# Second layernorm and residual add of the last two batch units moved to the Pool engine, with the hand-over into the FFN phase reordered on the other engines

A Trainium2 kernel in raw Bass, reviewed for correctness before it was run.

## The reference

~~~python
import numpy as np
import jax
import jax.numpy as jnp
def _softmax(x, axis=-1):
    return jax.nn.softmax(x, axis=axis)
def _gelu(x):
    return jax.nn.gelu(x, approximate=True)
def _silu(x):
    return jax.nn.silu(x)
def _sigmoid(x):
    return jax.nn.sigmoid(x)
def _layernorm(x, axis=-1, eps=1e-05):
    m = jnp.mean(x, axis=axis, keepdims=True)
    v = jnp.var(x, axis=axis, keepdims=True)
    return (x - m) / jnp.sqrt(v + eps)
def _scatter_add(tgt, idx, src, axis=0):
    return tgt.at[idx].add(src)
def _segment_sum(src, seg, n):
    return jax.ops.segment_sum(src, seg, n)
kernel_name = 'mk_sandwich_d1_jaxref_r8_332a55'
def setup_inputs(seed: int=0):
    np.random.seed(seed)
    _w = jnp.asarray
    def _L0_attn_setup():
        import jax, jax.numpy as jnp
        import numpy as np
        B, L, H, N2 = (8, 256, 128, 32)
        def s4_kernel(log_dt, C_re, C_im, log_A_re, A_im, L):
            dt = jnp.exp(log_dt)
            C = C_re + 1j * C_im
            A = -jnp.exp(log_A_re) + 1j * A_im
            dtA = A * dt[:, None]
            Ck = C * (jnp.exp(dtA) - 1.0) / A
            K = jnp.exp(dtA[:, :, None] * jnp.arange(L, dtype=jnp.float32))
            return 2.0 * jnp.einsum('hn,hnl->hl', Ck, K).real
        key = jax.random.key(seed)
        ks = jax.random.split(key, 8)
        return {'x': jax.random.normal(ks[0], (B, L, H), dtype=jnp.float32), 'log_dt': jax.random.uniform(ks[1], (H,), dtype=jnp.float32) * (np.log(0.1) - np.log(0.001)) + np.log(0.001), 'C_re': jax.random.normal(ks[2], (H, N2), dtype=jnp.float32), 'C_im': jax.random.normal(ks[3], (H, N2), dtype=jnp.float32), 'log_A_re': jax.random.normal(ks[4], (H, N2), dtype=jnp.float32), 'A_im': jnp.ones((H, N2), dtype=jnp.float32), 'D': jax.random.normal(ks[5], (H,), dtype=jnp.float32), 'W': jax.random.normal(ks[6], (2 * H, H), dtype=jnp.float32) * (1.0 / np.sqrt(H)), 'b': jax.random.normal(ks[7], (2 * H,), dtype=jnp.float32) * 0.01}
    _L0_attn_in = _L0_attn_setup()
    def _L0_ffn_setup():
        import jax, jax.numpy as jnp
        import numpy as np
        DIM = 128
        HIDDEN = 384
        SCALE = 1.0 / 127.0
        def _dequant(w_int, dtype):
            return w_int.astype(dtype) * jnp.asarray(SCALE, dtype)
        key = jax.random.key(seed)
        k_x, k_g, k_u, k_d = jax.random.split(key, 4)
        x = jax.random.normal(k_x, (4, 256, DIM), dtype=jnp.float32)
        w_gate = jax.random.randint(k_g, (HIDDEN, DIM), -127, 128, dtype=jnp.int32)
        w_up = jax.random.randint(k_u, (HIDDEN, DIM), -127, 128, dtype=jnp.int32)
        w_down = jax.random.randint(k_d, (DIM, HIDDEN), -127, 128, dtype=jnp.int32)
        return {'x': x, 'w_gate': w_gate, 'w_up': w_up, 'w_down': w_down}
    _L0_ffn_in = _L0_ffn_setup()
    _d = {'L0_attn_x': _L0_attn_in['x'], 'L0_attn_log_dt': _L0_attn_in['log_dt'], 'L0_attn_C_re': _L0_attn_in['C_re'], 'L0_attn_C_im': _L0_attn_in['C_im'], 'L0_attn_log_A_re': _L0_attn_in['log_A_re'], 'L0_attn_A_im': _L0_attn_in['A_im'], 'L0_attn_D': _L0_attn_in['D'], 'L0_attn_W': _L0_attn_in['W'], 'L0_attn_b': _L0_attn_in['b'], 'L0_ffn_w_gate': _L0_ffn_in['w_gate'], 'L0_ffn_w_up': _L0_ffn_in['w_up'], 'L0_ffn_w_down': _L0_ffn_in['w_down']}
    _x0 = _d['L0_attn_x']
    _d['L0_attn_x'] = jax.random.normal(jax.random.fold_in(jax.random.key(seed), 1), (8, 512, 128), dtype=_x0.dtype)
    del _x0
    return _d
def reference(L0_attn_x, L0_attn_log_dt, L0_attn_C_re, L0_attn_C_im, L0_attn_log_A_re, L0_attn_A_im, L0_attn_D, L0_attn_W, L0_attn_b, L0_ffn_w_gate, L0_ffn_w_up, L0_ffn_w_down):
    def _L0_attn_ref(x, log_dt, C_re, C_im, log_A_re, A_im, D, W, b):
        import jax, jax.numpy as jnp
        import numpy as np
        B, L, H, N2 = (8, 256, 128, 32)
        def s4_kernel(log_dt, C_re, C_im, log_A_re, A_im, L):
            dt = jnp.exp(log_dt)
            C = C_re + 1j * C_im
            A = -jnp.exp(log_A_re) + 1j * A_im
            dtA = A * dt[:, None]
            Ck = C * (jnp.exp(dtA) - 1.0) / A
            K = jnp.exp(dtA[:, :, None] * jnp.arange(L, dtype=jnp.float32))
            return 2.0 * jnp.einsum('hn,hnl->hl', Ck, K).real
        Lx = x.shape[1]
        k = s4_kernel(log_dt, C_re, C_im, log_A_re, A_im, Lx)
        xt = jnp.transpose(x, (0, 2, 1))
        n = 2 * Lx
        y = jnp.fft.irfft(jnp.fft.rfft(xt, n=n) * jnp.fft.rfft(k, n=n), n=n)[..., :Lx]
        y = y + xt * D[:, None]
        y = jax.nn.gelu(y, approximate=False)
        z = jnp.einsum('oh,bhl->bol', W, y) + b[None, :, None]
        a, g = jnp.split(z, 2, axis=1)
        y = a * jax.nn.sigmoid(g)
        return jnp.transpose(y, (0, 2, 1)) + x
    def _L0_ffn_ref(x, w_gate, w_up, w_down):
        import jax, jax.numpy as jnp
        import numpy as np
        DIM = 128
        HIDDEN = 384
        SCALE = 1.0 / 127.0
        def _dequant(w_int, dtype):
            return w_int.astype(dtype) * jnp.asarray(SCALE, dtype)
        wg = _dequant(w_gate, x.dtype)
        wu = _dequant(w_up, x.dtype)
        wd = _dequant(w_down, x.dtype)
        gate = jnp.einsum('bsd,hd->bsh', x, wg)
        up = jnp.einsum('bsd,hd->bsh', x, wu)
        h = jax.nn.silu(gate) * up
        return jnp.einsum('bsh,dh->bsd', h, wd)
    x = L0_attn_x
    x = x + _layernorm(_L0_attn_ref(_layernorm(x, axis=-1), L0_attn_log_dt, L0_attn_C_re, L0_attn_C_im, L0_attn_log_A_re, L0_attn_A_im, L0_attn_D, L0_attn_W, L0_attn_b), axis=-1)
    x = x + _layernorm(_L0_ffn_ref(_layernorm(x, axis=-1), L0_ffn_w_gate, L0_ffn_w_up, L0_ffn_w_down), axis=-1)
    return x
_drawn_inputs = setup_inputs
def setup_inputs(seed=0):
    import zlib
    import numpy as np
    out = dict(_drawn_inputs(seed))
    spreads = {'L0_attn_A_im': (1.0, 0.2)}
    factors = {'L0_attn_b': 8.0}
    for name, (base, spread) in spreads.items():
        noise = np.random.default_rng([zlib.crc32(name.encode()), seed]).standard_normal(out[name].shape)
        drawn = base * np.exp(spread * noise) if base else spread * noise
        out[name] = jnp.asarray(drawn.astype(out[name].dtype))
    for name, factor in factors.items():
        out[name] = (out[name] * factor).astype(out[name].dtype)
    return out
~~~

## The kernel before

This version passed the check below.

Parts that the change does not touch are left out, as marked.

~~~python
from contextlib import ExitStack
import numpy as np
import concourse.bass as bass
from concourse import mybir
B, L, H, N2 = 8, 512, 128, 32
HID = 384
P = 128
M = L // 2
MT = M // P
F = L
FT = F // P
T = L // P
J = HID // P
HQ = H // 2
NR = 32
NA = L // NR
NA1 = NA + 1
PAIR = 2
EPS = 1e-5
SCALE = 1.0 / 127.0
ROUND = 1.5 * 2.0**23
TWO_PI = 6.283185
UNIT = T * H
# ... lines 24 to 27 left out
ALU = mybir.AluOpType
ACT = mybir.ActivationFunctionType
def shape_constants():
# ... lines 31 to 41 left out
    gen = np.concatenate([np.tile(powers, (P, 1)), np.where(is_re, 0.25, 0.0), *signs, np.full((P, 1), np.pi / 2)], axis=1)
    out = {"fwd": fwd, "inv": inv, "rot": rot, "gen": gen, "ident": np.eye(P), "parts3": np.eye(3)}
    return {k: np.ascontiguousarray(v, dtype=np.float32) for k, v in out.items()}
def build(nc, d):
    es = ExitStack()
    with es:
        def sb(name, shape, dt=F32):
            return es.enter_context(nc.sbuf_tensor(name, shape, dt))
        def sem(name):
            return es.enter_context(nc.semaphore(name))
        x_tok = sb("x_tok", [P, B, T, H])
        u_tok = sb("u_tok", [P, B, T, H])
        fold = sb("fold", [P, 2, MT, B, H])
# ... lines 55 to 77 left out
        mv = sb("mv", [P, 2, PAIR * T, 2])
        rs = sb("rs", [P, 2, PAIR * T])
        nb = sb("nb", [P, 2, PAIR * T])
        st3 = sb("st3", [P, 2, T, 6])
        mv3 = sb("mv3", [P, 2, T, 2])
# ... lines 83 to 88 left out
        GA, GB = HQ * NA1, HQ * NR
# ... lines 90 to 96 left out
        th = pool_a[:, 4 * L:6 * L].rearrange("p (s t h) -> p s t h", s=2, t=T)
        tbuf = pool_a[:, 6 * L:9 * L].rearrange("p (s t h) -> p s t h", s=3, t=T)
        odd = pool_a[:, 9 * L:10 * L].rearrange("p (s m) -> p s m", s=2)
        pool_b = sb("pool_b", [P, 3 * GB])
# ... lines 101 to 115 left out
        bank = [es.enter_context(nc.psum_tensor(f"bank{i}", [P, 512], F32)) for i in range(8)]
# ... lines 117 to 187 left out
        step2 = sem("step2")
        rs2 = sem("rs2")
        w2_done = sem("w2_done")
        x1_done = sem("x1_done")
        bn3 = sem("bn3")
        mv3_s = sem("mv3_s")
# ... lines 194 to 212 left out
        PH = NA1 + NR
        def rows(ap, n):
            return ap.unsqueeze(1).to_broadcast([P, n, ap.shape[1]])
        def cols(ap, n):
            return ap.unsqueeze(2).to_broadcast([P, ap.shape[1], n])
        def seq(ap, b):
            return ap[:, bass.ds(b, 1), :, :].rearrange("p a t h -> p (a t) h")
        def tile_of(ap, b, t):
# ... lines 221 to 223 left out
        def fold_pair(tt, j, done):
            b = slice(PAIR * j, PAIR * j + PAIR)
            for mt in range(MT):
                for c, op in ((0, ALU.add), (1, ALU.subtract)):
                    last = tt(fold[:, c, mt, b, :], u_tok[:, b, MT + mt, :], u_tok[:, b, mt, :], op)
            last.then_inc(done, 1)
        GATE, UP = (0, 1), (6, 2, 7)
        def turn_bank(i, s):
            return bank[6 + s] if isinstance(i, int) and i < 2 else bank[3]
        def out_tile(i, s, t):
            b = bank[3] if isinstance(i, int) and i == B - 1 and t >= T // 2 else bank[4 + s]
            return b[:, H * t:H * t + H]
        def t_slot(i, s):
            return {B - 2: 2, B - 1: 0}.get(i, s) if isinstance(i, int) else s
        def past(i, n):
# ... lines 239 to 245 left out
        def _(sp):
            sp.dma_start(ssm[:], d["ssm"].rearrange("p (k h) -> p k h", k=5)).then_inc(ssm_in, 16)
            xd = d["x"].rearrange("b (t p) h -> p b t h", p=P)
            def load_x(j):
                for b in range(PAIR * j, PAIR * j + PAIR):
                    sp.dma_start(x_tok[:, b], xd[:, b]).then_inc(x_in[j], 16)
            load_x(0)
            sp.dma_start(gen[:], d["gen"]).then_inc(gen_in, 16)
# ... lines 254 to 266 left out
            with sp.Fori(0, B - 1) as i:
                sp.wait_ge(o_done, i + 1)
                sp.dma_start(od[:, bass.ds(i, 1)], x_tok[:, bass.ds(i, 1)]).then_inc(stored, 16)
            for k in range(2):
                sp.wait_ge(o_done, B + k)
                half = slice(T // 2 * k, T // 2 * (k + 1))
                sp.dma_start(od[:, B - 1, half], x_tok[:, B - 1, half]).then_inc(stored, 16)
            sp.wait_ge(stored, 16 * (B + 1))
        @block.gpsimd
        def _(pool):
            tt = nc.gpsimd.tensor_tensor
            nc.gpsimd.memset(half_neg[:], -0.5).then_inc(setup_p, 1)
            nc.gpsimd.memset(eps_t[:], EPS).then_inc(setup_p, 1)
            nc.gpsimd.memset(zero_t[:], 0.0).then_inc(setup_p, 1)
            nc.gpsimd.memset(ones3[:], 1.0).then_inc(setup_p, 1)
            nc.gpsimd.memset(p_mat, 0.0).then_inc(g_zero, 1)
            pool.wait_ge(setup_p, 4)
            def rstd(n, mean_var, rs_, nb_, step, done):
                k = rs_.shape[1]
                tt(rs_, mean_var[:, :, 1], eps_t[:, 0:k], ALU.add).then_inc(step, 1)
                pool.wait_ge(step, 3 * n + 1)
                tt(rs_, rs_, half_neg[:, 0:k], ALU.pow).then_inc(step, 1)
# ... lines 289 to 292 left out
            def ln1_rstd(j):
                pool.wait_ge(ln1_mv, j + 1)
                if j >= 2:
                    pool.wait_ge(u_ready, j - 1)
                rstd(j, mv[:, j % 2], rs[:, j % 2], nb[:, j % 2], ln1_step, ln1_rs)
            def ln1_fold(j):
                pool.wait_ge(u_ready, j + 1)
                fold_pair(nc.gpsimd.tensor_tensor, j, fold_ready)
            sm = [small[:, k] for k in range(19)]
            g_, w_, cr, ci = sm[0], ssm[:, 1], ssm[:, 2], ssm[:, 3]
# ... lines 303 to 312 left out
            s_wait()
            s_op(sm[12], sm[6], sm[7], ALU.add)
            s_op(sm[8], cr, g_, ALU.mult)
            s_op(sm[9], ci, w_, ALU.mult)
# ... lines 317 to 319 left out
            s_op(sm[14], sm[9], sm[8], ALU.subtract)
            s_op(sm[15], sm[10], sm[11], ALU.add)
            s_wait()
            ln1_rstd(0)
# ... lines 324 to 338 left out
            s_wait()
            nc.gpsimd.tensor_scalar(sm[4], sm[4], -1.0, None, ALU.add).then_inc(g_sm, 1)
            count[0] += 1
            s_wait()
# ... lines 343 to 346 left out
            s_wait()
            tt(sm[16], sm[6], sm[7], ALU.add).then_inc(g_ck, 1)
            tt(sm[17], sm[8], sm[9], ALU.subtract).then_inc(g_ck, 1)
            pool.wait_ge(g_mag_b, 1)
            pool.wait_ge(g_sin_b, 1)
            tt(b_mat, mag_b.rearrange("p (h r) -> p h r", h=HQ), k_b.rearrange("p (h r) -> p h r", h=HQ), ALU.mult).then_inc(g_b, 1)
            ln1_rstd(3)
            pool.wait_ge(ffn_w, 1)
            pool.wait_ge(ffn_wh, 1)
            tt(wl[:], w_ffn[:, 0:2 * HID], wh[:].bitcast(F32), ALU.subtract).then_inc(ffn_wl, 1)
            ln1_fold(3)
            def product(i, s):
                pool.wait_ge(k_ready, 2)
                if past(i, 2):
                    pool.wait_ge(eo_done, i - 1)
                else:
                    pool.wait_ge(fwd_out, FT)
                if past(i, 1):
                    pool.wait_ge(im_done, i)
                tt(term_p[:, 0], spectrum(0, i), kspec[:, 1], ALU.mult).then_inc(terms_p, 1)
                tt(term_p[:, 1], spectrum(1, i), kspec[:, 0], ALU.mult).then_inc(terms_p, 1)
                pool.wait_ge(terms_p, 2 * i + 2)
                tt(yspec[:, s, 1], term_p[:, 0], term_p[:, 1], ALU.add).then_inc(im_done, 1)
            def rstd2(i, s):
                pool.wait_ge(mv2_s, i + 1)
                if isinstance(i, int) and i >= B - 2:
                    pool.wait_ge(w2_done, i - 1)
                rstd(i, mv[:, s, 0:T], rs[:, s, 0:T], nb[:, s, 0:T], step2, rs2)
            def rstd3(i, s):
                pool.wait_ge(mv3_s, i + 1)
                rstd(i, mv3[:, s], rs3[:, s], nb3[:, s], step3, rs3_s)
            def rstd4(i, s, tiles=range(T), late=0):
                pool.wait_ge(mv4, i + 1 + late)
                k = slice(tiles[0], tiles[-1] + 1)
                rstd(i + late, mv[:, s, k], rs[:, s, k], nb[:, s, k], step4, rs4)
            product(0, 0)
            product(1, 1)
            pool.wait_ge(fwd_out, 2 * FT)
            product(2, 0)
            def step(i, s):
                rstd2(i - 2, s)
                product(i + 2, s)
            product(3, 1)
            pool.wait_ge(fwd_out, FT * (B // PAIR))
            pool.wait_ge(u_ready, B // PAIR)
            unit_steps(pool, 2, B - 2, step)
            rstd3(0, 0)
            rstd3(1, 1)
            rstd2(B - 4, 0)
            rstd2(B - 3, 1)
            rstd3(2, 0)
            rstd2(B - 2, 0)
            rstd2(B - 1, 1)
            def ffn_step(i, s):
                rstd3(i + 2, s)
                rstd4(i - 1, 1 - s)
            ffn_step(1, 1)
            unit_steps(pool, 2, B - 2, ffn_step)
            rstd4(B - 3, 1)
            rstd4(B - 2, 0)
            rstd4(B - 1, 1, (0, 1))
            rstd4(B - 1, 1, (2, 3), late=1)
        @block.scalar
        def _(act):
            a = nc.scalar.activation
            act.wait_ge(ssm_in, 16)
            a(small[:, 0], ssm[:, 0], ACT.Exp).then_inc(g_exp, 1)
            a(small[:, 1], ssm[:, 4], ACT.Exp).then_inc(g_exp, 1)
            act.wait_ge(g_arg_a, 1)
            a(mag_a, mag_a, ACT.Exp).then_inc(g_mag_a, 1)
            def normalise(src, dst, rs_, nb_, done):
                n = rs_.shape[1]
                for t in range(n):
                    last = a(dst(t), src(t), ACT.Identity, scale=rs_[:, t:t + 1], bias=nb_[:, t:t + 1])
                last.then_inc(done, 1)
            def load_tables(f):
                a(unread[:, 0:1], eps_t[:, 0:1], f)
            def ln1_norm(j):
                act.wait_ge(ln1_rs, j + 1)
                n = PAIR * T if j else T
                normalise(lambda n: tile_of(x_tok, PAIR * j + n // T, n % T), lambda n: tile_of(u_tok, PAIR * j + n // T, n % T),
                          rs[:, j % 2, 0:n], nb[:, j % 2, 0:n], u_ready)
            def evacuate(j, lo=0, hi=FT):
                for ft in range(lo, hi):
                    act.wait_ge(fwd_done, FT * j + ft + 1)
                    a(spec[:, :, ft, PAIR * j:PAIR * j + PAIR, :], bank[ft][:].rearrange("p (c b h) -> p c b h", c=2, b=PAIR),
                      ACT.Copy).then_inc(fwd_out, 1)
            ln1_norm(0)
            ln1_norm(1)
            act.wait_ge(gen_in, 16)
            act.wait_ge(g_tb, 1)
            a(t_b, t_b, ACT.Identity, bias=gen[:, PH:PH + 1]).then_inc(g_tb_phase, 1)
            act.wait_ge(g_arg_b, 1)
            a(mag_b, mag_b, ACT.Exp).then_inc(g_mag_b, 1)
            evacuate(0, 0, 3)
            load_tables(ACT.Sin)
            act.wait_ge(g_fa, 2)
            a(k_a[:, 0], k_a[:, 0], ACT.Sin, scale=TWO_PI).then_inc(g_sin_a, 1)
            a(k_a[:, 1], k_a[:, 1], ACT.Sin, scale=-TWO_PI, bias=gen[:, PH + 4:PH + 5]).then_inc(g_sin_a, 1)
            evacuate(0, 3)
            ln1_norm(2)
            evacuate(1, 0, 1)
            act.wait_ge(g_fb, 1)
            a(k_b, k_b, ACT.Sin, scale=TWO_PI).then_inc(g_sin_b, 1)
            act.wait_ge(misc_in, 96)
            a(w_out[:, 0:H], w_out[:, 0:H], ACT.Copy, scale=0.5).then_inc(w_half, 1)
            act.wait_ge(ffn_in, 16)
            evacuate(1, 1)
# ... lines 455 to 479 left out
            def tanh(i, s):
# ... lines 481 to 486 left out
                last.then_inc(tanh_done, 1)
            def norm2(i, s):
                act.wait_ge(rs2, i + 1)
                k = t_slot(i, s)
                normalise(lambda t: tbuf[:, k, t], lambda t: tbuf[:, k, t], rs[:, s, 0:T], nb[:, s, 0:T], w2_done)
            def norm3(i, s):
                act.wait_ge(rs3_s, i + 1)
                if past(i, 2):
                    act.wait_ge(vt_done, i - 1)
                normalise(lambda t: tile_of(x_tok, i, t), lambda t: vbuf[:, s, t], rs3[:, s], nb3[:, s], v_done)
            def norm4(i, s, tiles=range(T), late=0):
                act.wait_ge(rs4, i + 1 + late)
                k = slice(tiles[0], tiles[-1] + 1)
                normalise(lambda t: out_tile(i, s, tiles[t]), lambda t: tbuf[:, 1 - s, tiles[t]], rs[:, s, k], nb[:, s, k], w4_done)
            def v_high(i, s):
                act.wait_ge(vt_done, i + 1)
                if past(i, 2):
                    act.wait_ge(gu_done, J * i - J)
                a(vh[:, s], turn_bank(i, s)[:], ACT.Copy).then_inc(vh_done, 1)
            def silu(i, s, j):
                n = J * i + j
                r = (J * s + j) % 2
                act.wait_ge(gu_done, n + 1)
                if past(n, 2):
                    act.wait_ge(h_done, n - 1)
                a(sg[:, r], bank[GATE[r]][:], ACT.Silu).then_inc(silu_done, 1)
            def step(i, s, older=True):
                odd_copy(i, s)
                gelu(i, s)
                tanh(i - 1, 1 - s)
                if older:
                    norm2(i - 2, s)
            odd_copy(0, 0)
            gelu(0, 0)
            evacuate(3, 2)
            step(1, 1, older=False)
            unit_steps(act, 2, B - 2, step)
            odd_copy(B - 2, 0)
            gelu(B - 2, 0)
            tanh(B - 3, 1)
            odd_copy(B - 1, 1)
            norm3(0, 0)
            gelu(B - 1, 1)
            tanh(B - 2, 0)
            v_high(0, 0)
            load_tables(ACT.Silu)
            norm3(1, 1)
            silu(0, 0, 0)
            v_high(1, 1)
            norm2(B - 4, 0)
            silu(0, 0, 1)
            tanh(B - 1, 1)
            silu(0, 0, 2)
            norm3(2, 0)
            def ffn_step(i, s, more=2):
                silu(i, s, 0)
                silu(i, s, 1)
                if more >= 1:
                    v_high(i + 1, 1 - s)
                norm4(i - 2, s)
                if more >= 2:
                    norm3(i + 2, s)
                silu(i, s, 2)
            silu(1, 1, 0)
            norm2(B - 3, 1)
            silu(1, 1, 1)
            v_high(2, 0)
            norm2(B - 2, 0)
            norm3(3, 1)
            silu(1, 1, 2)
            norm2(B - 1, 1)
            unit_steps(act, 2, B - 2, ffn_step)
            ffn_step(B - 2, 0, more=1)
            ffn_step(B - 1, 1, more=0)
            norm4(B - 2, 0)
            norm4(B - 1, 1, (0, 1))
            norm4(B - 1, 1, (2, 3), late=1)
        @block.vector
        def _(dve):
            tt, ts, stt = nc.vector.tensor_tensor, nc.vector.tensor_scalar, nc.vector.scalar_tensor_tensor
            def moments(n, src, st_, mv_, bn, done):
                k = st_.shape[1]
                for t in range(k):
                    nc.vector.bn_stats(st_[:, t, :], src(t)).then_inc(bn, 1)
                dve.wait_ge(bn, n + k)
                nc.vector.memset(held[:], 0.0)
                for t in range(k):
                    last = nc.vector.bn_aggr(mv_[:, t, :], st_[:, t, :])
                last.then_inc(done, 1)
            def ln1_moments(j):
                dve.wait_ge(x_in[j], 16 * PAIR)
                if j >= 2:
                    dve.wait_ge(ln1_rs, j - 1)
                moments(PAIR * T * j, lambda n: tile_of(x_tok, PAIR * j + n // T, n % T), st[:, j % 2], mv[:, j % 2], ln1_bn, ln1_mv)
            dve.wait_ge(g_exp, 2)
            stt(small[:, 2], small[:, 0], -1.0, small[:, 1], ALU.mult, ALU.mult).then_inc(g_rate, 1)
            stt(small[:, 3], ssm[:, 1], float(1 / (2 * np.pi)), small[:, 1], ALU.mult, ALU.mult).then_inc(g_rate, 1)
            ln1_moments(0)
            dve.wait_ge(g_rate, 2)
            dve.wait_ge(gen_in, 16)
            dve.wait_ge(g_sm, 3)
            nc.vector.reciprocal(small[:, 13], small[:, 12]).then_inc(g_recip, 1)
            tt(mag_a, cols(small[:, 2, :], NA1), rows(pow_a, HQ), ALU.mult).then_inc(g_arg_a, 1)
            ln1_moments(1)
            dve.wait_ge(ln1_rs, 1)
            for t in range(T):
                last = ts(u_tok[:, 1, t], x_tok[:, 1, t], rs[:, 0, T + t:T + t + 1], nb[:, 0, T + t:T + t + 1], ALU.mult, ALU.add)
            last.then_inc(u1_ready, 1)
            dve.wait_ge(u1_ready, 1)
            dve.wait_ge(u_ready, 1)
            fold_pair(tt, 0, fold_v)
            tt(t_b.rearrange("p (h r) -> p h r", h=HQ), cols(small[:, 3, :], NR), rows(pow_b, HQ), ALU.mult).then_inc(g_tb, 1)
            ln1_moments(2)
            tt(t_a.rearrange("p (h k) -> p h k", h=HQ), cols(small[:, 3, :], NA1), rows(pow_a, HQ), ALU.mult).then_inc(g_ta, 1)
            dve.wait_ge(g_ta, 1)
            ts(k_a[:, 1], t_a, ROUND, -ROUND, ALU.add, ALU.add).then_inc(g_ka, 1)
            dve.wait_ge(g_ka, 1)
            tt(k_a[:, 0], t_a, k_a[:, 1], ALU.subtract).then_inc(g_fa, 1)
            dve.wait_ge(g_fa, 1)
            stt(k_a[:, 1], k_a[:, 0], -1.0, k_a[:, 0], ALU.mult, ALU.max).then_inc(g_fa, 1)
            dve.wait_ge(g_tb_phase, 1)
            ts(k_b, t_b, ROUND, -ROUND, ALU.add, ALU.add).then_inc(g_kb, 1)
            dve.wait_ge(g_kb, 1)
            tt(k_b, t_b, k_b, ALU.subtract).then_inc(g_fb, 1)
# ... lines 611 to 620 left out
            dve.wait_ge(g_uv, 4)
            stt(small[:, 10], small[:, 17], gen[:, PH + 3:PH + 4], small[:, 8], ALU.mult, ALU.add).then_inc(g_uv, 1)
            stt(small[:, 11], small[:, 17], gen[:, PH + 2:PH + 3], small[:, 9], ALU.mult, ALU.add).then_inc(g_uv, 1)
            dve.wait_ge(g_uv, 6)
            for v, c in ((1, 10), (0, 11)):
# ... lines 626 to 628 left out
            for q in range(2):
                pp = slice(64 * q, 64 * q + 64)
                tt(p_mat[pp, :, NA * q:NA * q + NA], sin_a[pp, 0, :, 0:NA], sin_a[pp, 1, :, 0:NA], ALU.add).then_inc(g_pp, 1)
            ln1_moments(3)
            dve.wait_ge(misc_in, 96)
# ... lines 634 to 651 left out
            kqv = kq.rearrange("p (r q a) -> p q a r", r=NR, q=2)
            tt(kq[:, 0:2 * NA:NA], kq[:, 0:2 * NA:NA], d_col[:], ALU.add).then_inc(kd_added, 1)
            dve.wait_ge(kd_added, 1)
            for q in range(2):
                high = kqv[:, q, NA // 2:NA, :]
                low = kqv[:, q, 0:NA // 2, :][:, ::-1, ::-1]
                for c, op in ((0, ALU.add), (1, ALU.subtract)):
                    tt(kfold[:, c, q].rearrange("p (a r) -> p a r", r=NR), high, low, op).then_inc(k_folded, 1)
            b_op(tt(bias_w[:, 1], bias_w[:, 0], bias_b[:, 1], ALU.subtract))
            b_op(ts(bias_w[:, 2], bias3[:], parts3[:, 0:1], None, ALU.mult))
            b_op(stt(bias_w[:, 3], bias_w[:, 0], parts3[:, 1:2], bias_w[:, 2], ALU.mult, ALU.add))
            b_op(stt(bias_w[:, 2], bias_w[:, 1], parts3[:, 2:3], bias_w[:, 3], ALU.mult, ALU.add))
            nc.vector.tensor_copy(bias_b[:, 2], bias_w[:, 2]).then_inc(bias_ready, 1)
            dve.wait_ge(kf_done, 1)
# ... lines 666 to 668 left out
            for c, k in ((0, 2), (1, 0)):
                dve.wait_ge(kr_turned, c + 1)
                for ft in range(FT):
                    last = stt(kspec[:, c, ft], bank[7][:, H * ft:H * ft + H], rot[:, k, ft:ft + 1], kspec[:, c, ft],
                               ALU.mult, ALU.add)
                last.then_inc(k_ready, 1)
            def product(i, s):
# ... lines 676 to 684 left out
            def unfold(i, s):
                dve.wait_ge(odd_out, i + 1)
                if past(i, 2):
                    dve.wait_ge(gelu_done, i - 1)
                tt(ypre[:, s, M:L], bank[s][:, 0:M], odd[:, s], ALU.add)
                tt(ypre[:, s, 0:M], bank[s][:, 0:M], odd[:, s], ALU.subtract).then_inc(y_done, 1)
            def gated(i, s):
                dve.wait_ge(tanh_done, i + 1)
                if isinstance(i, int) and i == B - 1:
                    dve.wait_ge(x1_done, B - 3)
                elif past(i, 2) and not (isinstance(i, int) and i == B - 2):
                    dve.wait_ge(x1_done, i - 1)
                for k in range(2):
                    a_ = bank[2 + 2 * s + k][:].rearrange("p (t o) -> p t o", t=2)[:, :, 0:H]
                    last = stt(tbuf[:, t_slot(i, s), 2 * k:2 * k + 2, :], th[:, s, 2 * k:2 * k + 2, :], 1.0, a_, ALU.add, ALU.mult)
                last.then_inc(t_done, 1)
            def add_u(i, s):
                dve.wait_ge(t_done, i + 1)
                tt(tbuf[:, t_slot(i, s)], tbuf[:, t_slot(i, s)], seq(u_tok, i), ALU.add).then_inc(tu_done, 1)
            def moments2(i, s):
                dve.wait_ge(tu_done, i + 1)
                if isinstance(i, int) and i >= B - 2:
                    dve.wait_ge(rs2, i - 1)
                moments(T * i, lambda t: tbuf[:, t_slot(i, s), t], st[:, s, 0:T], mv[:, s, 0:T], bn2, mv2_s)
            def add_x(i, s):
                dve.wait_ge(w2_done, i + 1)
                tt(seq(x_tok, i), seq(x_tok, i), tbuf[:, t_slot(i, s)], ALU.add).then_inc(x1_done, 1)
            def moments3(i, s):
                dve.wait_ge(x1_done, i + 1)
                moments(T * i, lambda t: tile_of(x_tok, i, t), st3[:, s], mv3[:, s], bn3, mv3_s)
            def v_low(i, s):
                dve.wait_ge(vh_done, i + 1)
# ... lines 717 to 728 left out
            def add_out(i, s, tiles=range(T), late=0):
                dve.wait_ge(w4_done, i + 1 + late)
                k = slice(tiles[0], tiles[-1] + 1)
                tt(seq(x_tok, i)[:, k], seq(x_tok, i)[:, k], tbuf[:, 1 - s, k], ALU.add).then_inc(o_done, 1)
            def step(i, s, older=True):
                unfold(i, s)
                product(i + 2, s)
                gated(i - 1, 1 - s)
                add_u(i - 1, 1 - s)
                moments2(i - 1, 1 - s)
                if older:
                    add_x(i - 2, s)
            product(0, 0)
            product(1, 1)
            unfold(0, 0)
            dve.wait_ge(fwd_out, 2 * FT)
            product(2, 0)
            step(1, 1, older=False)
            dve.wait_ge(fwd_out, FT * (B // PAIR))
            unit_steps(dve, 2, B - 2, step)
            moments3(0, 0)
            unfold(B - 2, 0)
            moments3(1, 1)
            gated(B - 3, 1)
            add_u(B - 3, 1)
            unfold(B - 1, 1)
            moments2(B - 3, 1)
            gated(B - 2, 0)
            v_low(0, 0)
            add_u(B - 2, 0)
            moments3(2, 0)
            moments2(B - 2, 0)
            hidden(0, 0, 0)
            v_low(1, 1)
            add_x(B - 4, 0)
            hidden(0, 0, 1)
            gated(B - 1, 1)
            add_u(B - 1, 1)
            hidden(0, 0, 2)
            moments2(B - 1, 1)
            def ffn_step(i, s, more=2):
                hidden(i, s, 0)
                if more >= 2:
                    moments3(i + 2, s)
                hidden(i, s, 1)
                if more >= 1:
                    v_low(i + 1, 1 - s)
                add_out(i - 2, s)
                moments4(i - 1, 1 - s)
                hidden(i, s, 2)
            hidden(1, 1, 0)
            moments3(3, 1)
            add_x(B - 3, 1)
            hidden(1, 1, 1)
            v_low(2, 0)
            add_x(B - 2, 0)
            moments4(0, 0)
            hidden(1, 1, 2)
            add_x(B - 1, 1)
            unit_steps(dve, 2, B - 2, ffn_step)
            ffn_step(B - 2, 0, more=1)
            ffn_step(B - 1, 1, more=0)
            moments4(B - 1, 1, (0, 1))
            add_out(B - 2, 0)
            moments4(B - 1, 1, (2, 3), late=1)
            add_out(B - 1, 1, (0, 1))
            add_out(B - 1, 1, (2, 3), late=1)
        @block.tensor
        def _(pe):
            mm = nc.tensor.matmul
            pe.wait_ge(fwd_in, 16)
            pe.wait_ge(ln1_rs, 1)
            for n in range(2):
                mm(bank[4][:], fwd[:, 0, 0, 0:P], fwd[:, 0, 0, :], start=True, stop=True)
            def forward(j, ft):
                if ft == 0:
                    pe.wait_ge(fold_v if j % 2 == 0 else fold_ready, j // 2 + 1)
                if j:
                    pe.wait_ge(fwd_out, FT * (j - 1) + ft + 1)
                for c in range(2):
                    for mt in range(MT):
                        last = mm(bank[ft][:, PAIR * H * c:PAIR * H * (c + 1)], fwd[:, c, mt, P * ft:P * ft + P],
                                  fold[:, c, mt, PAIR * j:PAIR * j + PAIR, :].rearrange("p b h -> p (b h)"),
                                  start=(mt == 0), stop=(mt == MT - 1))
                last.then_inc(fwd_done, 1)
            for ft in range(FT):
                forward(0, ft)
            for ft in range(FT):
                forward(1, ft)
            forward(2, 0)
            forward(2, 1)
            pe.wait_ge(g_b, 1)
            pe.wait_ge(g_pp, 2)
            for h in range(HQ):
                last = mm(bank[4 + h // 16][0:2 * NA, NR * (h % 16):NR * (h % 16) + NR], p_mat[:, h, :], b_mat[:, h, :],
                          start=True, stop=True)
                if h % 16 == 15:
                    last.then_inc(k2_done, 1)
            pe.wait_ge(misc_in, 96)
            pe.wait_ge(k2_out, 4)
            for r in range(NR):
                last = nc.tensor.transpose(bank[4 + r // 16][0:HQ, 2 * NA * (r % 16):2 * NA * (r % 16) + 2 * NA],
                                           k2s[:, :, r], ident[0:2 * NA, 0:2 * NA])
                if r % 16 == 15:
                    last.then_inc(kq_done, 1)
            forward(2, 2)
            pe.wait_ge(k_folded, 4)
            for c in range(2):
                for mt in range(MT):
                    for q in range(2):
                        n = (c * MT + mt) * 2 + q
                        last = nc.tensor.transpose(bank[6][:, HQ * n:HQ * n + HQ], kfold[:, c, q, P * mt:P * mt + P],
                                                   ident[0:HQ, 0:HQ])
            last.then_inc(kt_done, 1)
            forward(2, 3)
            pe.wait_ge(kt_out, 1)
            for c in range(2):
                for ft in range(FT):
                    for mt in range(MT):
                        last = mm(bank[4 + 3 * c][:, H * ft:H * ft + H], fwd[:, c, mt, P * ft:P * ft + P], kfold_t[:, c, mt, :],
                                  start=(mt == 0), stop=(mt == MT - 1))
                last.then_inc(kf_done, 1)
            forward(3, 0)
            forward(3, 1)
            def inverse(i, s):
                pe.wait_ge(re_done, i + 1)
                if past(i, 2):
                    pe.wait_ge(y_done, i - 1)
                else:
                    pe.wait_ge(fwd_out, 3 * FT + i + 1)
                for c in range(2):
                    if c == 1:
                        pe.wait_ge(im_done, i + 1)
                    for ft in range(FT):
                        last = mm(bank[s][:, M * c:M * c + M], yspec[:, s, c, ft, :], inv[:, c, ft, :],
                                  start=(ft == 0), stop=(ft == FT - 1))
                last.then_inc(eo_done, 1)
            def linear(i, s):
                pe.wait_ge(gelu_done, i + 1)
                if past(i, 2):
                    pe.wait_ge(t_done, i - 1)
                elif i == 0:
                    pe.wait_ge(fwd_out, 4 * FT)
                for t in range(T):
                    o = bank[2 + 2 * s + t // 2][:, 2 * H * (t % 2):2 * H * (t % 2) + 2 * H]
                    mm(o, ones3[:], bias_b[:, 2], start=True, stop=False)
                    last = mm(o, yact[:, s, P * t:P * t + P], w_out[:], start=False, stop=True)
                last.then_inc(z_done, 1)
            def turn_v(i, s):
                pe.wait_ge(v_done, i + 1)
                if past(i, 2):
                    pe.wait_ge(vl_done, i)
                for t in range(T):
                    last = nc.tensor.transpose(turn_bank(i, s)[:, P * t:P * t + P], vbuf[:, s, t, :], ident[:])
                last.then_inc(vt_done, 1)
            def gate_up(i, s, j):
                n = J * i + j
                r = (J * s + j) % 2
                if j == 0:
                    pe.wait_ge(vl_done, i + 1)
                for k, b in ((0, bank[GATE[r]]), (1, bank[UP[j]])):
                    if k == 0 and past(n, 2):
                        pe.wait_ge(silu_done, n - 1)
                    if k == 1 and past(n, J):
                        pe.wait_ge(h_done, n - J + 1)
                    o = slice(HID * k + P * j, HID * k + P * j + P)
                    mm(b[:], wh[:, o], vh[:, s, :], start=True, stop=False)
                    mm(b[:], wh[:, o], vl[:, s, :], start=False, stop=False)
                    last = mm(b[:], wl[:, o], vh[:, s, :], start=False, stop=True)
                last.then_inc(gu_done, 1)
            def down(i, s, tiles=range(T)):
                pe.wait_ge(h_done, J * i + J)
                if past(i, 2):
                    pe.wait_ge(w4_done, i - 1)
                else:
                    pe.wait_ge(t_done, B)
                for t in tiles:
                    for j in range(J):
                        last = mm(out_tile(i, s, t), hb[:, s, j, P * t:P * t + P],
                                  w_ffn[:, 2 * HID + H * j:2 * HID + H * j + H], start=(j == 0), stop=(j == J - 1))
                last.then_inc(dn_done, 1)
            pe.wait_ge(inv_in, 16)
            inverse(0, 0)
            forward(3, 2)
            forward(3, 3)
            pe.wait_ge(bias_ready, 1)
            pe.wait_ge(w_half, 1)
            pe.wait_ge(setup_p, 4)
            def step(i, s):
                inverse(i + 1, 1 - s)
                linear(i, s)
            step(0, 0)
            step(1, 1)
            unit_steps(pe, 2, B - 2, step)
            pe.wait_ge(ffn_wl, 1)
            step(B - 2, 0)
            turn_v(0, 0)
            linear(B - 1, 1)
            pe.wait_ge(y_done, B)
            gate_up(0, 0, 0)
            turn_v(1, 1)
            pe.wait_ge(t_done, B - 1)
            gate_up(0, 0, 1)
            pe.wait_ge(vl_done, 2)
            gate_up(0, 0, 2)
            def ffn_step(i, s, more=True):
                gate_up(i, s, 0)
                gate_up(i, s, 1)
                if more:
                    turn_v(i + 1, 1 - s)
                down(i - 1, 1 - s)
                gate_up(i, s, 2)
            ffn_step(1, 1)
            unit_steps(pe, 2, B - 2, ffn_step)
            ffn_step(B - 2, 0)
            ffn_step(B - 1, 1, more=False)
            down(B - 1, 1, (0, 1))
            down(B - 1, 1, (2, 3))
def kernel(L0_attn_x, L0_attn_log_dt, L0_attn_C_re, L0_attn_C_im, L0_attn_log_A_re, L0_attn_A_im, L0_attn_D,
           L0_attn_W, L0_attn_b, L0_ffn_w_gate, L0_ffn_w_up, L0_ffn_w_down):
    import concourse.bacc as bacc
    from concourse.bass_utils import run_bass_kernel_spmd
    def spread(p):
        q = np.asarray(p).reshape(2, HQ, N2).transpose(0, 2, 1)
        return np.stack([q, q], axis=1).reshape(P, HQ)
    x = np.asarray(L0_attn_x)
    log_dt = np.broadcast_to(np.asarray(L0_attn_log_dt)[:, None], (H, N2))
    arrays = {
        "x": np.concatenate([x[:, M - 1::-1], x[:, M:]], axis=1),
        "ssm": np.concatenate([spread(p) for p in (L0_attn_log_A_re, L0_attn_A_im, L0_attn_C_re, L0_attn_C_im, log_dt)], axis=1),
        "d": np.asarray(L0_attn_D).reshape(2, HQ).T,
        "w": np.asarray(L0_attn_W).T,
        "b": np.broadcast_to(np.asarray(L0_attn_b)[None, :], (3, 2 * H)),
        "ffn": np.concatenate([np.asarray(L0_ffn_w_gate).T, np.asarray(L0_ffn_w_up).T,
                               np.asarray(L0_ffn_w_down).T.reshape(J, P, H).transpose(1, 0, 2).reshape(P, HID)], axis=1),
# ... lines 964 to 967 left out
    d = {k[3:]: nc.dram_tensor(k, v.shape, mybir.dt.from_np(v.dtype), kind="ExternalInput").ap() for k, v in arrays.items()}
    d["out"] = nc.dram_tensor("out", (B, L, H), F32, kind="ExternalOutput").ap()
# ... lines 970 to 973 left out
~~~

## The change

The change relieves ScalarE and VectorE where the S4 phase hands over to the FFN phase. For units B-2 and B-1, GpSimd now applies the second layernorm and adds the result into `x_tok`, using a new `norm2_add_x`. ScalarE's remaining `norm2(B - 3, 1)` and VectorE's `add_x(B - 3, 1)` move earlier, and a wait on `rs2` stands in for the removed VectorE adds. On TensorE, `forward(3, 2)` is issued before `inverse(0, 0)` to fill an idle gap.

~~~diff
--- before.py
+++ after.py
@@ -396,12 +396,26 @@
             rstd2(B - 3, 1)
             rstd3(2, 0)
             rstd2(B - 2, 0)
             rstd2(B - 1, 1)
+            def norm2_add_x(i, s):
+                pool.wait_ge(rs2, i + 1)
+                pool.wait_ge(w2_done, i)
+                k = t_slot(i, s)
+                for t in range(T):
+                    last = nc.gpsimd.tensor_scalar(tbuf[:, k, t], tbuf[:, k, t], rs[:, s, t:t + 1], nb[:, s, t:t + 1],
+                                                   ALU.mult, ALU.add)
+                last.then_inc(w2_done, 1)
+                pool.wait_ge(w2_done, i + 1)
+                pool.wait_ge(x1_done, i)
+                tt(seq(x_tok, i), seq(x_tok, i), tbuf[:, k], ALU.add).then_inc(x1_done, 1)
             def ffn_step(i, s):
                 rstd3(i + 2, s)
                 rstd4(i - 1, 1 - s)
-            ffn_step(1, 1)
+            rstd3(3, 1)
+            norm2_add_x(B - 2, 0)
+            rstd4(0, 0)
+            norm2_add_x(B - 1, 1)
             unit_steps(pool, 2, B - 2, ffn_step)
             rstd4(B - 3, 1)
             rstd4(B - 2, 0)
             rstd4(B - 1, 1, (0, 1))
@@ -546,16 +560,14 @@
                 norm4(i - 2, s)
                 if more >= 2:
                     norm3(i + 2, s)
                 silu(i, s, 2)
+            norm2(B - 3, 1)
             silu(1, 1, 0)
-            norm2(B - 3, 1)
             silu(1, 1, 1)
             v_high(2, 0)
-            norm2(B - 2, 0)
             norm3(3, 1)
             silu(1, 1, 2)
-            norm2(B - 1, 1)
             unit_steps(act, 2, B - 2, ffn_step)
             ffn_step(B - 2, 0, more=1)
             ffn_step(B - 1, 1, more=0)
             norm4(B - 2, 0)
@@ -776,16 +788,15 @@
                 add_out(i - 2, s)
                 moments4(i - 1, 1 - s)
                 hidden(i, s, 2)
             hidden(1, 1, 0)
+            add_x(B - 3, 1)
             moments3(3, 1)
-            add_x(B - 3, 1)
             hidden(1, 1, 1)
             v_low(2, 0)
-            add_x(B - 2, 0)
             moments4(0, 0)
             hidden(1, 1, 2)
-            add_x(B - 1, 1)
+            dve.wait_ge(rs2, B)
             unit_steps(dve, 2, B - 2, ffn_step)
             ffn_step(B - 2, 0, more=1)
             ffn_step(B - 1, 1, more=0)
             moments4(B - 1, 1, (0, 1))
@@ -849,8 +860,9 @@
                                   start=(mt == 0), stop=(mt == MT - 1))
                 last.then_inc(kf_done, 1)
             forward(3, 0)
             forward(3, 1)
+            forward(3, 2)
             def inverse(i, s):
                 pe.wait_ge(re_done, i + 1)
                 if past(i, 2):
                     pe.wait_ge(y_done, i - 1)
@@ -908,9 +920,8 @@
                                   w_ffn[:, 2 * HID + H * j:2 * HID + H * j + H], start=(j == 0), stop=(j == J - 1))
                 last.then_inc(dn_done, 1)
             pe.wait_ge(inv_in, 16)
             inverse(0, 0)
-            forward(3, 2)
             forward(3, 3)
             pe.wait_ge(bias_ready, 1)
             pe.wait_ge(w_half, 1)
             pe.wait_ge(setup_p, 4)
~~~

## The check

The check is the build for the chip, then a run in the instruction-level simulator with its race detector on. The run must end, and the outputs must be finite and agree with the reference within bounds. The ways it can end:

A. it passes
B. a data race: two accesses to the same memory (SBUF, PSUM or DRAM) that nothing orders, a PSUM bank conflict among them
C. a semaphore race: a wait that different increments can meet, or an increment or clear that is not ordered with a wait and can change what the wait sees
D. deadlock or hang: instructions wait on each other for ever, whether the build finds the cycle, the simulator stops, or the run times out
E. NaN or inf turns up in an output or on the way
F. wrong values: finite, but they differ from the reference by more than the check allows
G. a read of memory that was never written or still holds another tile's data, or an access out of bounds
H. the build refuses the kernel: no space, an operand or instruction that the hardware rules do not allow, or a check of the builder such as low-precision accumulation
I. the chip stops the program with an error

## The review, before the run

B = 8, T = 4. The units that move are 6 (slot 0, `t_slot` 2) and 7 (slot 1, `t_slot` 0).

**Shared counters.** `w2_done` is raised by ScalarE for units 0–5 and now by Pool for 6 and 7. `pool.wait_ge(w2_done, i)` makes Pool see 6 before it raises 7. `x1_done` has the same split, guarded by `pool.wait_ge(x1_done, i)`. Totals stay at 8, and `moments3(6)` and `moments3(7)` find 7 and 8. Safe.

**`tbuf`.** `norm2_add_x(6)` rewrites slot 2 after `rs2` >= 7. That implies `mv2_s` >= 7, so `gated`, `add_u` and the `bn_stats` reads are finished. Unit 7 uses slot 0 and follows `gated(7)`, which waits for `x1_done` >= 5. `norm4(0,0)` overwrites slot 1 after `rs4` >= 1, and that chain passes `moments4(0,0)`, which follows `add_x(5,1)` on VectorE. `norm4(1,1)` overwrites slot 0 after `rstd4(1,1)`, which comes later on Pool than `norm2_add_x(7)`. Safe.

**`rs`, `nb`.** `rstd4(0,0)` rewrites slot 0 after `norm2_add_x(6)` on the same engine, with a `w2_done` >= 7 wait between. Slot 1 is alike for unit 7. `rstd2(7)` waits for `w2_done` >= 6, so ScalarE's `norm2(5)` has finished reading. Safe.

**`x_tok`.** Pool has already waited for `u_ready` >= 4 and `ln1_mv` >= 4, so the loads and first-layernorm reads are behind it. Safe.

**`mv`, the least trusted place.** The second and fourth layernorms share it. `rstd2(6,0)` on Pool reads `mv[:, 0, 0:T]`. `moments4(0,0)` on VectorE must write that same slot, because `rstd4` reads `mv[:, s, k]` after `mv4`.

In the old code `add_x(B - 2, 0)` stood before `moments4(0, 0)`. It waited for `w2_done` >= 7, which came from ScalarE's `norm2(6)`, which had waited for `rs2` >= 7. That ordered the Pool read before the VectorE write. The add is gone from VectorE.

The replacement, `dve.wait_ge(rs2, B)`, stands after `hidden(1, 1, 2)`. It protects slot 1 for `moments4(1,1)` in the next step, but comes after `moments4(0, 0)`.

Other possible orderings before that write:
- `moments2(7,1)` waits for `rs2` >= 6, which covers `rstd2(5)` only.
- `add_x(5,1)` waits for `w2_done` >= 6, which again gives `rs2` >= 6.
- `hidden(1,1,1)` waits on `silu(1,1,1)`. The latest Pool values ScalarE had waited for are `rs3_s` >= 3 and `rs2` >= 6.
- `v_low(2,0)` goes through `vh_done`, `turn_v(2,0)` and `norm3(2,0)` to `rstd3(2,0)`, which Pool issues just before `rstd2(6)`.
- `down(0,0)`, which produces the data, waits on `h_done` and `t_done`; its predecessors on TensorE reach no later Pool instruction.
- `norm3(3,1)`, which needs `rs3_s` >= 4, follows `v_high(2,0)` on ScalarE. VectorE first depends on it through `hidden(1,1,2)`, after the write.

So no visible wait orders the Pool read before the VectorE write. The body of `moments4` is not shown; the old program order made an extra wait there unnecessary. In practice the read probably finishes much earlier, so wrong values are less likely than a detector report.

**Deadlock.** Pool's `rstd4(0,0)` needs `moments4(0,0)`, and nothing on that path needs `norm2_add_x(7)`. ScalarE's earlier `norm2(5,1)` needs `rs2` >= 6, produced before the `rstd3(2,0)` that `norm3(2,0)` already required. No cycle.

**TensorE.** `forward(3,2)` waits for `fwd_out` >= 11, and bank 2 belongs to the forward transform until `linear`. `inverse(0,0)` already needs 13. The `fwd_done` order is unchanged. Safe.

**Build and numerics.** `tensor_scalar` with two fp32 `[P, 1]` scalars, all in SBUF and with no PSUM operand, should be acceptable on GpSimd. The arithmetic is the same scale and bias.

Chances: A 14%, B 77%, C 2%, D 2%, E 0.5%, F 1.5%, G 0.5%, H 2%, I 0.5%.

Forecast: B

## The result

The version failed with a data race.

~~~text
RaceCondition: Single-core race (core 0)
WRITE(mv) without proper synchronization with prior op READ(mv) which is Pool instruction #118, but this WRITE is only synchronized with Pool instructions through #117.
Prior Instruction I-358 :  PL TensorTensor wait:S[w2_done]>=5 out=[dt.float32@rs_set:[[16, 128], [1, 4]]] in=[dt.float32@mv_set+1:[[32, 128], [2, 4]], dt.float32@eps_t_set:[[8, 128], [1, 4]]] op=AluOpType.add  update:S[step2]++1
Current Instruction I-1430 : DVE BNStatsAggregate out=[dt.float32@mv_set:[[32, 128], [1, 2]]] in=[dt.float32@st_set:[[96, 128], [1, 6]]] 
~~~

## The repair

A later version passed the same check. Against the failing version:

~~~diff
--- before.py
+++ after.py
@@ -787,18 +787,19 @@
                     v_low(i + 1, 1 - s)
                 add_out(i - 2, s)
                 moments4(i - 1, 1 - s)
                 hidden(i, s, 2)
             hidden(1, 1, 0)
             add_x(B - 3, 1)
             moments3(3, 1)
             hidden(1, 1, 1)
             v_low(2, 0)
+            dve.wait_ge(rs2, B - 1)
             moments4(0, 0)
             hidden(1, 1, 2)
             dve.wait_ge(rs2, B)
             unit_steps(dve, 2, B - 2, ffn_step)
             ffn_step(B - 2, 0, more=1)
             ffn_step(B - 1, 1, more=0)
             moments4(B - 1, 1, (0, 1))
             add_out(B - 2, 0)
             moments4(B - 1, 1, (2, 3), late=1)
~~~

## Why

**The fault.** The second and fourth layernorms share the statistics tile `mv`. `rstd2` on Pool reads slot `s` of it, and VectorE's `moments4` later overwrites the same slot. For slot 0 at the hand-over, the read belongs to unit 6 and the write to unit 0. After the change nothing orders the two.

**Who the two instructions are.** The prior instruction carries `wait:S[w2_done]>=5` and updates `step2`. `rstd2` waits with `pool.wait_ge(w2_done, i - 1)` for `i >= B - 2`, so the value 5 means `i` = 6, that is `rstd2(B - 2, 0)`. Its input `mv_set+1` with step 2 and count 4 is `mean_var[:, :, 1]` of slot 0 over T = 4 tiles. It is the first operation of `rstd`, the one that adds `eps_t`.

The current instruction is a VectorE `BNStatsAggregate` that writes two elements at the start of `mv_set` from the start of `st_set`. That is slot 0, tile 0. `moments3` uses `st3` and `mv3`. `moments2(B - 2, 0)` writes the slot before `rstd2` may read it. Later `moments4` calls stand behind `dve.wait_ge(rs2, B)`. This leaves `moments4(0, 0)`.

**Why the order was lost.** In the version before, VectorE ran `add_x(B - 2, 0)` just before `moments4(0, 0)`. That add waited for `w2_done` >= 7. The seventh raise came from ScalarE's `norm2(B - 2, 0)`, which itself had waited for `rs2` >= 7. So the add, by way of ScalarE, also ordered Pool's read of `mv` before VectorE's write.

The change moves both pieces of work to Pool's `norm2_add_x` and deletes the add from VectorE. The explicit substitute `dve.wait_ge(rs2, B)` stands two calls later, after `hidden(1, 1, 2)`. It covers slot 1 for unit 1, but comes too late for slot 0.

The strongest Pool order VectorE still has there runs back through `v_low(2, 0)`: `vh_done`, `vt_done`, `v_done`, then `rs3_s` >= 3 from `rstd3(2, 0)`. Pool issues `rstd2(B - 2, 0)` directly after that call. The message "only synchronized with Pool instructions through #117", with the read as #118, fits this boundary. Of `rs2` itself, `moments2(B - 1, 1)` and `add_x(B - 3, 1)` give only >= 6, which is unit 5.

**The repair.** The single line `dve.wait_ge(rs2, B - 1)` before `moments4(0, 0)` waits for `rs2` >= 7. Each `rstd2` call raises `rs2` once, in Pool order, so 7 means unit 6 is finished, its reads of `mv` included. This is a cure and not a way to quiet the checker: it restores the lost dependency directly. It closes no cycle, because `rstd2(B - 2, 0)` waits on other engines only for `mv2_s` >= 7 and `w2_done` >= 5, both produced from earlier work, and the Pool call before it, `rstd3(2, 0)`, is already needed by `v_low(2, 0)`.

The later wait for `rs2` >= 8 remains and still guards slot 1. The `forward(3, 2)` move, the earlier `norm2(B - 3, 1)`, the swap of `add_x(B - 3, 1)` with `moments3(3, 1)` and the Pool arithmetic are unchanged in the later version, which passed. None of them is itself the fault.

**Not settled.** The tool reported an unordered pair. It does not show that the write overtook the read, or that any output was wrong.

## On a chip

The missing order is real on a chip as well: the Trainium skill's architecture overview says engines run independently and that unsynchronised access to the same memory is a hazard. If VectorE's write landed first, unit 6 would be normalised, in whole or in part, with statistics of unit 0's FFN output, giving finite wrong values. How likely that is depends on timing, and nothing was run on a chip.

## The review in hindsight

The review forecast B and named the exact pair: Pool's `rstd2(6,0)` reading `mv` slot 0 against VectorE's `moments4(0,0)`. The deciding step was asking what the deleted `add_x(B - 2, 0)` had ordered besides its own data, and tracing `w2_done` >= 7 back through `norm2(6)` to `rs2` >= 7. It then placed the replacement wait in program order and saw that it "comes after `moments4(0, 0)`".

The list of remaining paths made this firm. Its line that `v_low(2,0)` reaches back to `rstd3(2,0)`, "which Pool issues just before `rstd2(6)`", agrees with the tool's boundary between #117 and #118. The reservation about the unshown body of `moments4` was reasonable, and the run settled it. No real flaw shows in the argument.

## What to carry to other kernels

When work moves from one engine to another, list every wait that leaves the old engine and ask which other buffers those waits protected, following the chain through third engines. A deleted add can be the only thing that keeps a later write on its engine behind another engine's read of a shared scratch tile. When a bare wait replaces it, check the wait's position and value for each slot separately: here one wait covered slot 1 and came after `moments4`'s first write to slot 0.
